# DeepFM forward pass: gathered embeddings, factorization-machine terms and a three-layer MLP

A Trainium2 kernel in raw Bass, and a series of changes to it. Each change is traced through the code, then its result is given.

The kernel scores 512 rows in four tiles of 128. Pool gathers the embedding rows of 26 fields as 13 chunks of two fields into the slots of `g`, and SP loads one late field of the last tile row by row. PE transposes each chunk, ACT rounds it to a high part and DVE subtracts to get a low part, so that each layer sums high and low products in PSUM. ACT also sums squares and DVE sums rows for the factorization-machine term, while the MLP of one tile runs between the chunks of the next. Counting semaphores order every step: `rows_in`, `late_in` and `late_pool_in` for landed rows, `xt_done`, `xhi_done` and `xlo_done` for the chunk pipeline, and `relu1a`, `relu1b` and `h1t_done` for the hidden layer.

## The inputs

The reference program's inputs, by name, type and shape:

~~~text
r_x_num: float32 [512, 13]
r_x_cat: int32 [512, 26]
L0_rec_bias: float32 [1]
L0_rec_w_num: float32 [13, 1]
L0_rec_lin_cat: float32 [26, 12500, 1]
L0_rec_v_num: float32 [13, 64]
L0_rec_v_cat: float32 [26, 12500, 64]
L0_rec_W1: float32 [1677, 1024]
L0_rec_b1: float32 [1024]
L0_rec_W2: float32 [1024, 512]
L0_rec_b2: float32 [512]
L0_rec_W3: float32 [512, 256]
L0_rec_b3: float32 [256]
L0_rec_Wo: float32 [256, 1]
L0_rec_bo: float32 [1]
~~~

## The kernel

This version passes the check below.

~~~python
from contextlib import ExitStack
import concourse.bass as bass
from concourse import mybir
P = 128
F32 = mybir.dt.float32
F32R = mybir.dt.float32r
BF16 = mybir.dt.bfloat16
I32 = mybir.dt.int32
ALU = mybir.AluOpType
ACT = mybir.ActivationFunctionType
AX = mybir.AxisListType
NUM = 13
FIELDS, VOCAB, K = 26, 12500, 64
ROW = K + 1
BATCH = 512
TILES = BATCH // P
LAST = TILES - 1
H1, H2, H3 = 1024, 512, 256
CHUNKS = FIELDS * K // P
GROUPS = (CHUNKS + 1) // 2
HALF = 512
QUARTER = 256
STACK = 32
NV = K + 2
NW0, NV0, NX0 = 0, H1, H1 + NV
NSEL0 = NX0 + BATCH
NCOLS = NSEL0 + P
NROWS = 16
W1_ITEMS, W2_ITEMS, W3_ITEMS = CHUNKS, (H1 // P) * H2 // H1, (H2 // P) * H3 // H1
ITEMS = W1_ITEMS + W2_ITEMS + W3_ITEMS
RING = 4
SLOTS = 3
LATE = 1
LATE_CHUNK = CHUNKS - 2
LATE0 = 2 * LATE_CHUNK + 2 - LATE
def chunks_of(j):
    return 2 * j, min(2 * j + 2, CHUNKS)
def deepfm_kernel(nc, x_cat, late_cat, table, numeric, row_consts, weights, out):
    with ExitStack() as ctx:
        def sb(name, shape, dt=F32):
            return ctx.enter_context(nc.sbuf_tensor(name, shape, dt))
        def ps(name, shape):
            return ctx.enter_context(nc.psum_tensor(name, shape, F32))
        def sem(name):
            return ctx.enter_context(nc.semaphore(name))
        cat = sb("cat", [P, TILES, FIELDS], I32)
        wrap = sb("wrap", [P, TILES * FIELDS])
        field_base = sb("field_base", [P, TILES, FIELDS], I32)
        rows = sb("rows", [P, TILES, FIELDS], I32)
        g = sb("g", [P, CHUNKS + 1, 2 * ROW])
        late_row = sb("late_row", [1, LATE * P], I32)
        ident = sb("ident", [P, P])
        ident_r = sb("ident_r", [P, P], F32R)
        raw = sb("raw", [P, RING, H1])
        w_hi = sb("w_hi", [P, ITEMS, H1], F32R)
        w_lo = sb("w_lo", [P, ITEMS, H1], F32R)
        num_r = sb("num_r", [P, NCOLS], F32R)
        consts = sb("consts", [P, H3 + 2])
        v_sq = sb("v_sq", [STACK, 1])
        x_hi = sb("x_hi", [P, SLOTS, P], F32R)
        x_lo = sb("x_lo", [P, SLOTS, P], F32R)
        h1t_hi = sb("h1t_hi", [P, H1 // P, P], F32R)
        h1t_lo = sb("h1t_lo", [P, H1 // P, P], F32R)
        h2t_hi = sb("h2t_hi", [P, H2 // P, P], F32R)
        h2t_lo = sb("h2t_lo", [P, H2 // P, P], F32R)
        junk_sq = sb("junk_sq", [P, 2 * P], BF16)
        junk_h3 = sb("junk_h3", [P, H3], BF16)
        junk_fm = sb("junk_fm", [P, K], BF16)
        field_sum = sb("field_sum", [P, 2, GROUPS, ROW])
        sq_sum = sb("sq_sum", [P, 2, GROUPS])
        num_terms = sb("num_terms", [P, TILES, NV + 2])
        lin_const = sb("lin_const", [P, 1])
        num_sq_half = sb("num_sq_half", [P, TILES])
        s_vec = sb("s_vec", [P, ROW])
        s_all = sb("s_all", [P, ROW])
        fm_a = sb("fm_a", [P, 1])
        fm_b = sb("fm_b", [P, 1])
        fm_c = sb("fm_c", [P, 1])
        fm = sb("fm", [P, TILES])
        deep = sb("deep", [P, TILES])
        hidden = sb("hidden", [P, NCOLS])
        h1 = hidden[:, 0:H1]
        h2 = hidden[:, H1:H1 + H2]
        x_sq = hidden[0:STACK, NX0:NX0 + BATCH]
        out_row = raw[0:1, 0, 0:BATCH]
        late_wrap = num_terms[:, :, :].rearrange("p t v -> p (t v)")[0:1, 0:LATE * P]
        acc1 = [ps(f"acc1_{i}", [P, HALF]) for i in range(2)]
        xt_ps = [ps(f"xt_ps{i}", [P, HALF]) for i in range(2)]
        ht_ps = [ps(f"ht_ps{i}", [P, HALF]) for i in range(2)]
        acc2 = ps("acc2", [P, HALF])
        acc3 = ps("acc3", [P, HALF])
        twin_ps = [ht_ps[0], ht_ps[1], acc2]
        quarter_ps = [ht_ps[0], ht_ps[1], xt_ps[1], acc1[0]]
        cat_in = [sem(f"cat_in{i}") for i in range(2)]
        late_cat_in = sem("late_cat_in")
        late_step = sem("late_step")
        late_ready = sem("late_ready")
        late_in = sem("late_in")
        late_pool_in = sem("late_pool_in")
        num_in = sem("num_in")
        consts_in = sem("consts_in")
        raw_in = [sem(f"raw_in{s}") for s in range(RING)]
        rows_in = [sem(f"rows_in{c}") for c in range(CHUNKS)]
        base_made = sem("base_made")
        zeros_made = sem("zeros_made")
        num_zeroed = sem("num_zeroed")
        ident_made = sem("ident_made")
        ident_r_made = sem("ident_r_made")
        index_step = sem("index_step")
        rows_ready = sem("rows_ready")
        hi_made = sem("hi_made")
        twin_made = sem("twin_made")
        lo_made = sem("lo_made")
        num_hi_made = sem("num_hi_made")
        num_lo_made = sem("num_lo_made")
        squares_made = sem("squares_made")
        num_ps = sem("num_ps")
        num_step = sem("num_step")
        xt_done = sem("xt_done")
        xhi_done = sem("xhi_done")
        xlo_done = sem("xlo_done")
        l1_done = sem("l1_done")
        l1_half0 = sem("l1_half0")
        squared = sem("squared")
        summed = sem("summed")
        relu1a = sem("relu1a")
        relu1b = sem("relu1b")
        h1t_done = sem("h1t_done")
        h1hi_done = sem("h1hi_done")
        h1lo_done = sem("h1lo_done")
        l2_done = sem("l2_done")
        relu2 = sem("relu2")
        relu2b = sem("relu2b")
        h2t_done = sem("h2t_done")
        h2hi_done = sem("h2hi_done")
        h2lo_done = sem("h2lo_done")
        l3_done = sem("l3_done")
        fm_step = sem("fm_step")
        fm_done = sem("fm_done")
        acc3_free = sem("acc3_free")
        deep_done = sem("deep_done")
        row_turned = sem("row_turned")
        result_done = sem("result_done")
        stored = sem("stored")
        block = ctx.enter_context(nc.Block())
        def quarter(q):
            return slice(q * QUARTER, (q + 1) * QUARTER)
        def xt(n):
            return xt_ps[n % 2][:, 0:P]
        def xt_rows(n):
            return xt_ps[n % 2][0:1, P:2 * P]
        def is_late(t, c):
            return t == LAST and c == LATE_CHUNK
        def slot_of(t, c):
            return CHUNKS if is_late(t, c) else c
        def slots_of(t, j):
            c0, c1 = chunks_of(j)
            return slice(c0, slot_of(t, c1 - 1) + 1, max(1, slot_of(t, c1 - 1) - c0))
        def embeddings(t, j):
            return g[:, slots_of(t, j), 1:1 + 2 * K]
        def linear(t, j):
            return g[:, slots_of(t, j), 0:2 * ROW:2 * ROW - 1]
        def chunk_landed(eng, t, c):
            if is_late(t, c):
                eng.wait_ge(late_in, 16 * LATE * P)
                if LATE == 1:
                    eng.wait_ge(late_pool_in, 16)
            else:
                eng.wait_ge(rows_in[c], 32 * (t + 1))
        @block.sync
        def _(sp):
            by_tile = x_cat.rearrange("(t p) f -> p t f", p=P)
            def weight(i):
                if i >= RING:
                    sp.wait_ge(lo_made, 2 * (i - RING + 1))
                sp.dma_start(raw[:, i % RING, :], weights[i]).then_inc(raw_in[i % RING], 16)
            def numeric_stacks(k0, k1):
                for k in range(k0, k1):
                    sp.dma_start(hidden[k * STACK:k * STACK + NROWS, :], numeric).then_inc(num_in, 16)
            sp.dma_start(cat[:, 0, :], x_cat[0:P, :]).then_inc(cat_in[0], 16)
            weight(0)
            weight(1)
            chunk_landed(sp, 0, 0)
            sp.dma_start(cat[:, 1:TILES, :], by_tile[:, 1:TILES, :]).then_inc(cat_in[1], 16)
            sp.dma_start(late_row[:, :], late_cat).then_inc(late_cat_in, 16)
            weight(2)
            chunk_landed(sp, 0, 1)
            weight(3)
            chunk_landed(sp, 0, 2)
            weight(4)
            weight(5)
            sp.wait_ge(num_zeroed, 1)
            numeric_stacks(0, 2)
            weight(6)
            numeric_stacks(2, 4)
            weight(7)
            sp.dma_start(consts[:, :], row_consts).then_inc(consts_in, 16)
            numbers = [sp.alloc_register(f"late_number{i}") for i in range(STACK)]
            def late_rows(first, end):
                for n in range(first, min(end, LATE * P)):
                    if n % STACK == 0:
                        sp.load(numbers, late_row[0:1, n:n + STACK])
                    a, p = 2 - LATE + n // P, n % P
                    sp.dma_start(g[p:p + 1, CHUNKS, a * ROW:(a + 1) * ROW],
                                 table[bass.ds(sp.snap(numbers[n % STACK]), 1), :]).then_inc(late_in, 16)
            sp.wait_ge(late_ready, LATE)
            for i in range(8, ITEMS):
                weight(i)
                late_rows(4 * (i - 8), 4 * (i - 7))
            late_rows(4 * (ITEMS - 8), LATE * P)
            flat = out.rearrange("b o -> o b")
            sp.wait_ge(result_done, LAST)
            sp.dma_start(flat[:, 0:LAST * P], out_row[:, 0:LAST * P]).then_inc(stored, 16)
            sp.wait_ge(result_done, TILES)
            sp.dma_start(flat[:, LAST * P:BATCH], out_row[:, LAST * P:BATCH]).then_inc(stored, 16)
            sp.wait_ge(stored, 32)
        @block.gpsimd
        def _(pool):
            pool.iota(field_base[:, :, :], [[0, TILES], [VOCAB, FIELDS]], base=0,
                      channel_multiplier=0).then_inc(base_made, 1)
            pool.memset(ident[:, :], 0.0).then_inc(zeros_made, 1)
            pool.wait_ge(zeros_made, 1)
            pool.affine_select(out=ident[:, :], in_=ident[:, :], compare_op=ALU.not_equal, fill=1.0,
                               base=0, pattern=[[-1, P]], channel_multiplier=1).then_inc(ident_made, 1)
            for t in range(TILES):
                if t < 2:
                    pool.wait_ge(rows_ready, t + 1)
                for c in range(CHUNKS):
                    late = is_late(t, c)
                    if t > 0 and not late:
                        pool.wait_ge(xt_done, (t - 1) * CHUNKS + c + 1)
                        if c % 2 == 0:
                            pool.wait_ge(squared, (t - 1) * GROUPS + c // 2 + 1)
                            pool.wait_ge(summed, 2 * ((t - 1) * GROUPS + c // 2 + 1))
                    for a in range(2 - LATE if late else 2):
                        pool.indirect_dma_start(
                            g[:, slot_of(t, c), a * ROW:(a + 1) * ROW], None, table,
                            bass.IndirectOffsetOnAxis(rows[:, t, 2 * c + a:2 * c + a + 1], 0))\
                            .then_inc(late_pool_in if late else rows_in[c], 16)
        @block.scalar
        def _(act):
            def high_part(i):
                act.wait_ge(raw_in[i % RING], 16 * (i // RING + 1))
                act.activation(w_hi[:, i, :], raw[:, i % RING, :], ACT.Copy).then_inc(hi_made, 1)
            def x_high(t, c):
                n = t * CHUNKS + c
                if n >= SLOTS:
                    act.wait_ge(l1_done, n - SLOTS + 1)
                act.wait_ge(xt_done, n + 1)
                act.activation(x_hi[:, n % SLOTS, :], xt(n), ACT.Copy).then_inc(xhi_done, 1)
            def squares(t, j):
                c0, c1 = chunks_of(j)
                for c in range(c0, c1):
                    chunk_landed(act, t, c)
                if j == 0 and t >= 2:
                    act.wait_ge(fm_done, t - 1)
                if t * GROUPS + j > 0:
                    act.wait_ge(squared, t * GROUPS + j)
                act.activation(junk_sq[:, 0:(c1 - c0) * P], embeddings(t, j), ACT.Square,
                               accum_out=sq_sum[:, t % 2, j:j + 1]).then_inc(squared, 1)
            def numeric_high():
                act.wait_ge(num_in, 64)
                act.activation(num_r[:, :], hidden[:, :], ACT.Copy).then_inc(num_hi_made, 1)
                act.activation(junk_h3[0:STACK, 0:K], hidden[0:STACK, NV0:NV0 + K], ACT.Square,
                               accum_out=v_sq[:, :]).then_inc(squares_made, 1)
            def numeric_squares():
                act.wait_ge(num_lo_made, 3)
                act.activation(x_sq, x_sq, ACT.Square).then_inc(squares_made, 1)
            def hidden1_relu(t):
                act.wait_ge(l1_half0, t + 1)
                act.activation(h1[:, 0:HALF], acc1[0][:, :], ACT.Relu).then_inc(relu1a, 1)
            def hidden1_high(t, a):
                act.wait_ge(h1t_done, 2 * t + a + 1)
                act.activation(h1t_hi[:, 4 * a:4 * a + 4, :], ht_ps[a][:, :], ACT.Copy)\
                   .then_inc(h1hi_done, 1)
            def hidden2_relu(t):
                act.wait_ge(l2_done, t + 1)
                act.activation(h2, acc2[:, :], ACT.Relu).then_inc(relu2, 1)
            def hidden2_high(t):
                act.wait_ge(h2t_done, t + 1)
                act.activation(h2t_hi[:, :, :], ht_ps[0][:, :], ACT.Copy).then_inc(h2hi_done, 1)
            act.wait_ge(ident_made, 1)
            act.activation(ident_r[:, :], ident[:, :], ACT.Copy).then_inc(ident_r_made, 1)
            high_part(0)
            high_part(1)
            for c in range(CHUNKS):
                x_high(0, c)
                if c + 2 <= W1_ITEMS + 1:
                    high_part(c + 2)
                if c % 2 or c == CHUNKS - 1:
                    squares(0, c // 2)
                if c == 7:
                    numeric_high()
                if c == 9:
                    numeric_squares()
            hidden1_relu(0)
            x_high(1, 0)
            high_part(15)
            x_high(1, 1)
            squares(1, 0)
            high_part(16)
            x_high(1, 2)
            high_part(17)
            x_high(1, 3)
            squares(1, 1)
            x_high(1, 4)
            hidden1_high(0, 0)
            hidden1_high(0, 1)
            x_high(1, 5)
            squares(1, 2)
            x_high(1, 6)
            hidden2_relu(0)
            x_high(1, 7)
            squares(1, 3)
            hidden2_high(0)
            for c in range(8, CHUNKS):
                x_high(1, c)
                if c % 2 or c == CHUNKS - 1:
                    squares(1, c // 2)
            for t in range(2, TILES):
                hidden1_relu(t - 1)
                x_high(t, 0)
                hidden1_high(t - 1, 0)
                hidden1_high(t - 1, 1)
                x_high(t, 1)
                squares(t, 0)
                x_high(t, 2)
                hidden2_relu(t - 1)
                x_high(t, 3)
                squares(t, 1)
                hidden2_high(t - 1)
                for c in range(4, CHUNKS):
                    x_high(t, c)
                    if c % 2 or c == CHUNKS - 1:
                        squares(t, c // 2)
            act.wait_ge(l1_half0, TILES)
            for q in range(2):
                act.activation(h1[:, quarter(q)], acc1[0][:, quarter(q)], ACT.Relu).then_inc(relu1a, 1)
            for q in range(4):
                act.wait_ge(h1t_done, 2 * LAST + q + 1)
                act.activation(h1t_hi[:, 2 * q:2 * q + 2, :], quarter_ps[q][:, 0:QUARTER], ACT.Copy)\
                   .then_inc(h1hi_done, 1)
            act.wait_ge(l2_done, TILES)
            act.activation(hidden[:, H1:H1 + QUARTER], acc2[:, 0:QUARTER], ACT.Relu).then_inc(relu2, 1)
            for a in range(2):
                act.wait_ge(h2t_done, TILES + a)
                act.activation(h2t_hi[:, 2 * a:2 * a + 2, :], ht_ps[a][:, 0:2 * P], ACT.Copy)\
                   .then_inc(h2hi_done, 1)
        @block.vector
        def _(dve):
            flat = cat[:, :, :].rearrange("p t f -> p (t f)")
            all_rows = rows[:, :, :].rearrange("p t f -> p (t f)")
            base = field_base[:, :, :].rearrange("p t f -> p (t f)")
            def row_numbers(cols, step):
                dve.tensor_scalar(wrap[:, cols], flat[:, cols], 0.0, float(VOCAB), ALU.is_lt, ALU.mult)\
                   .then_inc(index_step, 1)
                dve.wait_ge(index_step, step + 1)
                dve.scalar_tensor_tensor(wrap[:, cols], flat[:, cols], -float(VOCAB), wrap[:, cols],
                                         ALU.max, ALU.add).then_inc(index_step, 1)
                dve.wait_ge(index_step, step + 2)
                dve.wait_ge(base_made, 1)
                dve.scalar_tensor_tensor(all_rows[:, cols], wrap[:, cols], float(VOCAB - 1), base[:, cols],
                                         ALU.min, ALU.add).then_inc(rows_ready, 1)
            def late_row_numbers():
                dve.wait_ge(late_cat_in, 16)
                dve.tensor_scalar(late_wrap, late_row[:, :], 0.0, float(VOCAB), ALU.is_lt, ALU.mult)\
                   .then_inc(late_step, 1)
                dve.wait_ge(late_step, 1)
                dve.scalar_tensor_tensor(late_wrap, late_row[:, :], -float(VOCAB), late_wrap,
                                         ALU.max, ALU.add).then_inc(late_step, 1)
                dve.wait_ge(late_step, 2)
                for a in range(LATE):
                    cols = slice(a * P, (a + 1) * P)
                    dve.tensor_scalar(late_row[:, cols], late_wrap[:, cols], float(VOCAB - 1),
                                      float((LATE0 + a) * VOCAB), ALU.min, ALU.add).then_inc(late_ready, 1)
            def low_part(d):
                i, cols = d // 2, slice(d % 2 * HALF, (d % 2 + 1) * HALF)
                dve.wait_ge(twin_made, d + 1)
                dve.tensor_tensor(w_lo[:, i, cols], raw[:, i % RING, cols], twin_ps[d % 3][:, :],
                                  ALU.subtract).then_inc(lo_made, 1)
            def numeric_low(parts, cols):
                tile = num_r[parts, cols]
                dve.tensor_tensor(tile, hidden[parts, cols], tile.bitcast(F32), ALU.subtract)\
                   .then_inc(num_lo_made, 1)
            def numeric_terms():
                dve.wait_ge(num_ps, 1)
                terms = acc3[:, 0:TILES * (NV + 2)].rearrange("p (t v) -> p t v", t=TILES)
                dve.tensor_copy(num_terms[:, :, 0:NV + 1], terms[:, :, 0:NV + 1])\
                   .then_inc(acc3_free, 1)
                dve.wait_ge(consts_in, 16)
                dve.tensor_tensor(lin_const[:, :], consts[:, H3:H3 + 1], consts[:, H3 + 1:H3 + 2],
                                  ALU.add).then_inc(num_step, 1)
                dve.wait_ge(acc3_free, 1)
                dve.wait_ge(num_step, 1)
                dve.tensor_scalar(num_sq_half[:, :], num_terms[:, :, NV], -0.5, lin_const[:, :],
                                  ALU.mult, ALU.add).then_inc(num_step, 1)
                dve.wait_ge(num_step, 2)
                dve.tensor_tensor(num_terms[:, :, K], num_terms[:, :, K], num_sq_half[:, :],
                                  ALU.add).then_inc(num_step, 1)
            def x_low(t, c):
                n = t * CHUNKS + c
                dve.wait_ge(xhi_done, n + 1)
                dve.tensor_tensor(x_lo[:, n % SLOTS, :], xt(n), x_hi[:, n % SLOTS, :].bitcast(F32),
                                  ALU.subtract).then_inc(xlo_done, 1)
            def sums(t, j):
                for c in range(*chunks_of(j)):
                    chunk_landed(dve, t, c)
                dve.tensor_reduce(field_sum[:, t % 2, j, 0:K],
                                  embeddings(t, j).rearrange("p c (a k) -> p k c a", a=2),
                                  AX.XY, ALU.add).then_inc(summed, 1)
                dve.tensor_reduce(field_sum[:, t % 2, j, K:ROW], linear(t, j), AX.XY, ALU.add)\
                   .then_inc(summed, 1)
            def hidden1_relu(t):
                dve.wait_ge(l1_done, (t + 1) * CHUNKS)
                dve.tensor_scalar(h1[:, HALF:H1], acc1[1][:, :], 0.0, None, ALU.max).then_inc(relu1b, 1)
            def hidden1_low(t, a):
                dve.wait_ge(h1hi_done, 2 * t + a + 1)
                dve.tensor_tensor(h1t_lo[:, 4 * a:4 * a + 4, :],
                                  ht_ps[a][:, :].rearrange("p (c b) -> p c b", b=P),
                                  h1t_hi[:, 4 * a:4 * a + 4, :].bitcast(F32), ALU.subtract)\
                   .then_inc(h1lo_done, 1)
            def hidden2_low(t):
                dve.wait_ge(h2hi_done, t + 1)
                dve.tensor_tensor(h2t_lo[:, :, :], ht_ps[0][:, :].rearrange("p (c b) -> p c b", b=P),
                                  h2t_hi[:, :, :].bitcast(F32), ALU.subtract).then_inc(h2lo_done, 1)
            def interactions(t):
                dve.wait_ge(summed, 2 * (t + 1) * GROUPS)
                dve.tensor_reduce(s_vec[:, :], field_sum[:, t % 2, :, :].rearrange("p j k -> p k j"), AX.X,
                                  ALU.add).then_inc(fm_step, 1)
                dve.wait_ge(fm_step, 5 * t + 1)
                dve.tensor_tensor(s_all[:, :], s_vec[:, :], num_terms[:, t, 0:ROW], ALU.add)\
                   .then_inc(fm_step, 1)
                dve.wait_ge(squared, (t + 1) * GROUPS)
                dve.tensor_reduce(fm_b[:, :], sq_sum[:, t % 2, :], AX.X, ALU.add).then_inc(fm_step, 1)
                dve.wait_ge(fm_step, 5 * t + 3)
                dve.tensor_tensor_reduce(junk_fm[:, :], s_all[:, 0:K], s_all[:, 0:K], 0.5, 0.0,
                                         ALU.mult, ALU.add, fm_a[:, :]).then_inc(fm_step, 1)
                dve.scalar_tensor_tensor(fm_c[:, :], fm_b[:, :], -0.5, s_all[:, K:ROW],
                                         ALU.mult, ALU.add).then_inc(fm_step, 1)
                dve.wait_ge(fm_step, 5 * t + 5)
                dve.tensor_tensor(fm[:, t:t + 1], fm_c[:, :], fm_a[:, :], ALU.add).then_inc(fm_done, 1)
            def deep_sum(t):
                dve.wait_ge(l3_done, t + 1)
                dve.scalar_tensor_tensor(junk_h3[:, :], acc3[:, 0:H3], 0.0, consts[:, 0:H3],
                                         ALU.max, ALU.mult, accum_out=deep[:, t:t + 1])\
                   .then_inc(deep_done, 1)
            def result_row(t, n):
                dve.wait_ge(row_turned, t + 1)
                dve.tensor_copy(out_row[:, t * P:(t + 1) * P], xt_rows(n)).then_inc(result_done, 1)
            dve.wait_ge(cat_in[0], 16)
            row_numbers(slice(0, FIELDS), 0)
            dve.memset(hidden[:, :], 0.0).then_inc(num_zeroed, 1)
            low_part(0)
            low_part(1)
            for c in range(CHUNKS):
                x_low(0, c)
                if c == 2:
                    dve.wait_ge(cat_in[1], 16)
                    row_numbers(slice(FIELDS, TILES * FIELDS), 2)
                if c == 3:
                    late_row_numbers()
                low_part(2 * c + 2)
                low_part(2 * c + 3)
                if c % 2 or c == CHUNKS - 1:
                    sums(0, c // 2)
                if c == 7:
                    dve.wait_ge(num_hi_made, 1)
                    numeric_low(slice(2 * STACK, P), slice(0, NX0))
                if c == 8:
                    numeric_low(slice(STACK, 2 * STACK), slice(NX0, NCOLS))
                    numeric_low(slice(2 * STACK, 3 * STACK), slice(NX0, NCOLS))
                if c == 11:
                    numeric_terms()
            hidden1_relu(0)
            x_low(1, 0)
            low_part(28)
            low_part(29)
            x_low(1, 1)
            low_part(30)
            low_part(31)
            x_low(1, 2)
            low_part(32)
            low_part(33)
            x_low(1, 3)
            low_part(34)
            low_part(35)
            sums(1, 0)
            sums(1, 1)
            x_low(1, 4)
            dve.wait_ge(num_step, 3)
            interactions(0)
            hidden1_low(0, 0)
            hidden1_low(0, 1)
            x_low(1, 5)
            sums(1, 2)
            x_low(1, 6)
            x_low(1, 7)
            sums(1, 3)
            hidden2_low(0)
            x_low(1, 8)
            x_low(1, 9)
            sums(1, 4)
            x_low(1, 10)
            deep_sum(0)
            x_low(1, 11)
            sums(1, 5)
            x_low(1, 12)
            sums(1, 6)
            result_row(0, CHUNKS + 11)
            for t in range(2, TILES):
                hidden1_relu(t - 1)
                x_low(t, 0)
                hidden1_low(t - 1, 0)
                hidden1_low(t - 1, 1)
                x_low(t, 1)
                interactions(t - 1)
                sums(t, 0)
                x_low(t, 2)
                x_low(t, 3)
                sums(t, 1)
                hidden2_low(t - 1)
                x_low(t, 4)
                x_low(t, 5)
                sums(t, 2)
                x_low(t, 6)
                deep_sum(t - 1)
                x_low(t, 7)
                sums(t, 3)
                x_low(t, 8)
                result_row(t - 1, t * CHUNKS + 7)
                for c in range(9, CHUNKS):
                    x_low(t, c)
                    if c % 2 or c == CHUNKS - 1:
                        sums(t, c // 2)
            dve.wait_ge(l1_done, TILES * CHUNKS)
            for q in range(2, 4):
                dve.tensor_scalar(h1[:, quarter(q)], acc1[1][:, quarter(q - 2)], 0.0, None, ALU.max)\
                   .then_inc(relu1b, 1)
            for q in range(4):
                dve.wait_ge(h1hi_done, 2 * LAST + q + 1)
                dve.tensor_tensor(h1t_lo[:, 2 * q:2 * q + 2, :],
                                  quarter_ps[q][:, 0:QUARTER].rearrange("p (c b) -> p c b", b=P),
                                  h1t_hi[:, 2 * q:2 * q + 2, :].bitcast(F32), ALU.subtract)\
                   .then_inc(h1lo_done, 1)
            interactions(LAST)
            dve.wait_ge(l2_done, TILES + 1)
            dve.tensor_scalar(hidden[:, H1 + QUARTER:H1 + H2], xt_ps[0][:, 0:QUARTER], 0.0, None, ALU.max)\
               .then_inc(relu2b, 1)
            for a in range(2):
                dve.wait_ge(h2hi_done, TILES + a)
                dve.tensor_tensor(h2t_lo[:, 2 * a:2 * a + 2, :],
                                  ht_ps[a][:, 0:2 * P].rearrange("p (c b) -> p c b", b=P),
                                  h2t_hi[:, 2 * a:2 * a + 2, :].bitcast(F32), ALU.subtract)\
                   .then_inc(h2lo_done, 1)
            deep_sum(LAST)
            result_row(LAST, 1)
        @block.tensor
        def _(pe):
            halves = [(acc1[a], slice(a * HALF, (a + 1) * HALF)) for a in range(2)]
            pick = num_r[:, NSEL0:NCOLS]
            def twin(i):
                pe.wait_ge(hi_made, i + 1)
                for a in range(2):
                    d = 2 * i + a
                    if d >= 3:
                        pe.wait_ge(lo_made, d - 2)
                    pe.matmul(twin_ps[d % 3][:, :], ident_r[:, :], w_hi[:, i, a * HALF:(a + 1) * HALF],
                              start=True, stop=True).then_inc(twin_made, 1)
            def turn_rows(t, c):
                n = t * CHUNKS + c
                if n >= 2:
                    pe.wait_ge(xlo_done, n - 1)
                chunk_landed(pe, t, c)
                pe.transpose(xt(n), g[:, slot_of(t, c), 1:1 + P], ident[:, :]).then_inc(xt_done, 1)
            def layer1_a(t, c):
                n = t * CHUNKS + c
                if c == 0 and t > 0:
                    pe.wait_ge(relu1a, t)
                    pe.wait_ge(relu1b, t)
                pe.wait_ge(xhi_done, n + 1)
                for acc, w in halves:
                    pe.matmul(acc[:, :], x_hi[:, n % SLOTS, :], w_hi[:, c, w], start=(c == 0), stop=False)
            def layer1_b(t, c):
                n = t * CHUNKS + c
                if t == 0:
                    pe.wait_ge(lo_made, 2 * (c + 1))
                for acc, w in halves:
                    pe.matmul(acc[:, :], x_hi[:, n % SLOTS, :], w_lo[:, c, w], start=False, stop=False)
                pe.wait_ge(xlo_done, n + 1)
                for acc, w in halves:
                    mm = pe.matmul(acc[:, :], x_lo[:, n % SLOTS, :], w_hi[:, c, w], start=False, stop=False)
                mm.then_inc(l1_done, 1)
            def layer1_last(t):
                c = CHUNKS - 1
                n = t * CHUNKS + c
                if t == 0:
                    pe.wait_ge(lo_made, 2 * (c + 1))
                pe.wait_ge(xhi_done, n + 1)
                for a, (acc, w) in enumerate(halves):
                    pe.matmul(acc[:, :], x_hi[:, n % SLOTS, :], w_hi[:, c, w], start=False, stop=False)
                    pe.matmul(acc[:, :], x_hi[:, n % SLOTS, :], w_lo[:, c, w], start=False, stop=False)
                    if a == 0:
                        pe.wait_ge(xlo_done, n + 1)
                    pe.matmul(acc[:, :], x_lo[:, n % SLOTS, :], w_hi[:, c, w], start=False, stop=True)\
                        .then_inc(l1_half0 if a == 0 else l1_done, 1)
            def layer1_numeric(t):
                for acc, w in halves:
                    pe.matmul(acc[:, :], num_r[:, NX0 + t * P:NX0 + (t + 1) * P], num_r[:, w],
                              start=False, stop=False)
            def step(t, c):
                layer1_a(t, c)
                turn_rows(t, c + 1)
                layer1_b(t, c)
            def numeric_terms():
                pe.wait_ge(num_lo_made, 3)
                pe.wait_ge(squares_made, 2)
                for t in range(TILES):
                    at = t * (NV + 2)
                    pe.matmul(acc3[:, at:at + NV], num_r[:, NX0 + t * P:NX0 + (t + 1) * P],
                              num_r[:, NV0:NV0 + NV], start=True, stop=True)
                    mm = pe.matmul(acc3[:, at + NV:at + NV + 1], x_sq[:, t * P:(t + 1) * P], v_sq[:, :],
                                   start=True, stop=True)
                mm.then_inc(num_ps, 1)
            def turn_hidden1(t):
                for a, relu in enumerate((relu1a, relu1b)):
                    pe.wait_ge(relu, t + 1)
                    if t == 0:
                        pe.wait_ge(lo_made, 2 * ITEMS)
                    elif a == 0:
                        pe.wait_ge(h2lo_done, t)
                    else:
                        pe.wait_ge(h1lo_done, 2 * t)
                    for c in range(4):
                        mm = pe.transpose(ht_ps[a][:, c * P:(c + 1) * P],
                                          h1[:, a * HALF + c * P:a * HALF + (c + 1) * P], ident[:, :])
                    mm.then_inc(h1t_done, 1)
            def layer2(t, half):
                if half == 0:
                    if t > 0:
                        pe.wait_ge(relu2, t)
                    pe.matmul(acc2[:, :], pick, num_r[:, 0:H2], start=True, stop=False)
                chunks = [(c, W1_ITEMS + c // 2, slice(c % 2 * H2, (c % 2 + 1) * H2))
                          for c in range(4 * half, 4 * half + 4)]
                pe.wait_ge(h1hi_done, 2 * t + half + 1)
                for c, i, w in chunks:
                    pe.matmul(acc2[:, :], h1t_hi[:, c, :], w_hi[:, i, w], start=False, stop=False)
                    pe.matmul(acc2[:, :], h1t_hi[:, c, :], w_lo[:, i, w], start=False, stop=False)
                pe.wait_ge(h1lo_done, 2 * t + half + 1)
                for c, i, w in chunks:
                    mm = pe.matmul(acc2[:, :], h1t_lo[:, c, :], w_hi[:, i, w], start=False,
                                   stop=(c == H1 // P - 1))
                if half == 1:
                    mm.then_inc(l2_done, 1)
            def turn_hidden2(t):
                pe.wait_ge(relu2, t + 1)
                pe.wait_ge(h1lo_done, 2 * t + 1)
                for c in range(4):
                    mm = pe.transpose(ht_ps[0][:, c * P:(c + 1) * P], h2[:, c * P:(c + 1) * P],
                                      ident[:, :])
                mm.then_inc(h2t_done, 1)
            i3 = W1_ITEMS + W2_ITEMS
            def layer3_high(chunks):
                for c in chunks:
                    w = slice(c * H3, (c + 1) * H3)
                    pe.matmul(acc3[:, 0:H3], h2t_hi[:, c, :], w_hi[:, i3, w], start=False, stop=False)
                    pe.matmul(acc3[:, 0:H3], h2t_hi[:, c, :], w_lo[:, i3, w], start=False, stop=False)
            def layer3_low(chunks, last):
                for c in chunks:
                    mm = pe.matmul(acc3[:, 0:H3], h2t_lo[:, c, :], w_hi[:, i3, c * H3:(c + 1) * H3],
                                   start=False, stop=(last and c == H2 // P - 1))
                return mm
            def layer3_bias(t):
                if t == 0:
                    pe.wait_ge(acc3_free, 1)
                else:
                    pe.wait_ge(deep_done, t)
                pe.matmul(acc3[:, 0:H3], pick, num_r[:, H2:H2 + H3], start=True, stop=False)
            def layer3(t):
                layer3_bias(t)
                pe.wait_ge(h2hi_done, t + 1)
                layer3_high(range(4))
                pe.wait_ge(h2lo_done, t + 1)
                layer3_low(range(4), True).then_inc(l3_done, 1)
            def result_row(t, n):
                pe.wait_ge(fm_done, t + 1)
                pe.matmul(xt_rows(n), fm[:, t:t + 1], ident[:, :], start=True, stop=False)
                pe.wait_ge(deep_done, t + 1)
                pe.matmul(xt_rows(n), deep[:, t:t + 1], ident[:, :], start=False, stop=True)\
                    .then_inc(row_turned, 1)
            pe.wait_ge(ident_r_made, 1)
            twin(0)
            turn_rows(0, 0)
            for c in range(CHUNKS - 1):
                twin(c + 1)
                step(0, c)
                if c == 10:
                    numeric_terms()
                    layer1_numeric(0)
            twin(CHUNKS)
            layer1_last(0)
            turn_rows(1, 0)
            twin(14)
            step(1, 0)
            twin(15)
            step(1, 1)
            twin(16)
            step(1, 2)
            twin(17)
            step(1, 3)
            turn_hidden1(0)
            layer2(0, 0)
            step(1, 4)
            layer2(0, 1)
            step(1, 5)
            step(1, 6)
            turn_hidden2(0)
            step(1, 7)
            layer3(0)
            step(1, 8)
            layer1_numeric(1)
            step(1, 9)
            step(1, 10)
            layer1_a(1, 11)
            turn_rows(1, 12)
            pe.wait_ge(xlo_done, CHUNKS + 12)
            result_row(0, CHUNKS + 11)
            layer1_b(1, 11)
            layer1_last(1)
            for t in range(2, TILES):
                if t == 2:
                    pe.wait_ge(result_done, 1)
                turn_rows(t, 0)
                turn_hidden1(t - 1)
                layer2(t - 1, 0)
                step(t, 0)
                layer2(t - 1, 1)
                step(t, 1)
                step(t, 2)
                turn_hidden2(t - 1)
                step(t, 3)
                layer3(t - 1)
                step(t, 4)
                layer1_numeric(t)
                step(t, 5)
                step(t, 6)
                layer1_a(t, 7)
                turn_rows(t, 8)
                pe.wait_ge(xlo_done, t * CHUNKS + 8)
                result_row(t - 1, t * CHUNKS + 7)
                layer1_b(t, 7)
                pe.wait_ge(result_done, t)
                for c in range(8, CHUNKS - 1):
                    step(t, c)
                layer1_last(t)
            parts = [(acc2[:, 0:QUARTER], 0), (xt_ps[0][:, 0:QUARTER], QUARTER)]
            def part2(c, at):
                i, w0 = W1_ITEMS + c // 2, c % 2 * H2 + at
                return i, slice(w0, w0 + QUARTER)
            def part2_high(chunks, acc, at):
                for c in chunks:
                    i, w = part2(c, at)
                    pe.matmul(acc, h1t_hi[:, c, :], w_hi[:, i, w], start=False, stop=False)
                    pe.matmul(acc, h1t_hi[:, c, :], w_lo[:, i, w], start=False, stop=False)
            def part2_low(chunks, acc, at):
                for c in chunks:
                    i, w = part2(c, at)
                    mm = pe.matmul(acc, h1t_lo[:, c, :], w_hi[:, i, w], start=False,
                                   stop=(c == H1 // P - 1))
                return mm
            def turn_quarter(q):
                for c in range(2):
                    mm = pe.transpose(quarter_ps[q][:, c * P:(c + 1) * P],
                                      h1[:, (2 * q + c) * P:(2 * q + c + 1) * P], ident[:, :])
                mm.then_inc(h1t_done, 1)
            pe.wait_ge(relu2, LAST)
            for acc, at in parts:
                pe.matmul(acc, pick, num_r[:, at:at + QUARTER], start=True, stop=False)
            pe.wait_ge(h2lo_done, LAST)
            pe.wait_ge(relu1a, TILES)
            turn_quarter(0)
            pe.wait_ge(relu1a, TILES + 1)
            turn_quarter(1)
            pe.wait_ge(relu1b, TILES)
            turn_quarter(2)
            pe.wait_ge(h1hi_done, 2 * LAST + 1)
            for acc, at in parts:
                part2_high(range(0, 2), acc, at)
            pe.wait_ge(relu1b, TILES + 1)
            turn_quarter(3)
            pe.wait_ge(h1hi_done, 2 * LAST + 2)
            for acc, at in parts:
                part2_high(range(2, 4), acc, at)
            pe.wait_ge(h1lo_done, 2 * LAST + 2)
            for acc, at in parts:
                part2_low(range(0, 4), acc, at)
            pe.wait_ge(h1hi_done, 2 * LAST + 4)
            part2_high(range(4, 8), *parts[0])
            pe.wait_ge(h1lo_done, 2 * LAST + 4)
            part2_low(range(4, 8), *parts[0]).then_inc(l2_done, 1)
            part2_high(range(4, 8), *parts[1])
            pe.wait_ge(relu2, TILES)
            for c in range(2):
                mm = pe.transpose(ht_ps[0][:, c * P:(c + 1) * P], h2[:, c * P:(c + 1) * P], ident[:, :])
            mm.then_inc(h2t_done, 1)
            part2_low(range(4, 8), *parts[1]).then_inc(l2_done, 1)
            layer3_bias(LAST)
            pe.wait_ge(h2hi_done, TILES)
            layer3_high(range(0, 2))
            pe.wait_ge(relu2b, 1)
            for c in range(2):
                mm = pe.transpose(ht_ps[1][:, c * P:(c + 1) * P], h2[:, (2 + c) * P:(3 + c) * P], ident[:, :])
            mm.then_inc(h2t_done, 1)
            pe.wait_ge(h2lo_done, TILES)
            layer3_low(range(0, 2), False)
            pe.wait_ge(h2hi_done, TILES + 1)
            layer3_high(range(2, 4))
            pe.wait_ge(h2lo_done, TILES + 1)
            layer3_low(range(2, 4), True).then_inc(l3_done, 1)
            result_row(LAST, 1)
def kernel(r_x_num, r_x_cat, L0_rec_bias, L0_rec_w_num, L0_rec_lin_cat, L0_rec_v_num, L0_rec_v_cat,
           L0_rec_W1, L0_rec_b1, L0_rec_W2, L0_rec_b2, L0_rec_W3, L0_rec_b3, L0_rec_Wo, L0_rec_bo):
    import numpy as np
    import concourse.bacc as bacc
    from concourse.bass_utils import run_bass_kernel_spmd
    f32 = np.float32
    x_num, x_cat = np.asarray(r_x_num), np.ascontiguousarray(r_x_cat)
    W1, W2, W3 = np.asarray(L0_rec_W1), np.asarray(L0_rec_W2), np.asarray(L0_rec_W3)
    v_cat, lin_cat = np.asarray(L0_rec_v_cat), np.asarray(L0_rec_lin_cat)
    table = np.empty((FIELDS, VOCAB, ROW), f32)
    table[0::2, :, 1:], table[0::2, :, :1] = v_cat[0::2], lin_cat[0::2]
    table[1::2, :, :K], table[1::2, :, K:] = v_cat[1::2], lin_cat[1::2]
    table = table.reshape(FIELDS * VOCAB, ROW)
    numeric = np.zeros((NROWS, NCOLS), f32)
    numeric[:NUM, :H1] = W1[:NUM]
    numeric[NUM, :H1] = np.asarray(L0_rec_b1)
    numeric[NUM + 1, :H2] = np.asarray(L0_rec_b2)
    numeric[NUM + 1, H2:H2 + H3] = np.asarray(L0_rec_b3)
    numeric[:NUM, NV0:NV0 + K] = np.asarray(L0_rec_v_num)
    numeric[:NUM, NV0 + K:NV0 + K + 1] = np.asarray(L0_rec_w_num)
    numeric[:NUM, NX0:NSEL0] = x_num.T
    numeric[NUM, NX0:NSEL0] = 1.0
    numeric[NUM + 1, NSEL0:] = 1.0
    row_consts = np.empty((P, H3 + 2), f32)
    row_consts[:, :H3] = np.asarray(L0_rec_Wo)[:, 0]
    row_consts[:, H3] = np.asarray(L0_rec_bias)
    row_consts[:, H3 + 1] = np.asarray(L0_rec_bo)
    weights = np.concatenate([
        W1[NUM:].reshape(W1_ITEMS, P, H1),
        W2.reshape(W2_ITEMS, 2, P, H2).transpose(0, 2, 1, 3).reshape(W2_ITEMS, P, H1),
        W3.reshape(W3_ITEMS, 4, P, H3).transpose(0, 2, 1, 3).reshape(W3_ITEMS, P, H1)])
    late_cat = np.ascontiguousarray(x_cat[LAST * P:, LATE0:LATE0 + LATE].T).reshape(1, LATE * P)
    arrays = {"x_cat": x_cat, "late_cat": late_cat, "table": table, "numeric": numeric, "row_consts": row_consts,
              "weights": weights}
    nc = bacc.Bacc("TRN2", target_bir_lowering=False, num_devices=1)
    args = [nc.dram_tensor(f"in_{name}", a.shape, mybir.dt.from_np(a.dtype), kind="ExternalInput").ap()
            for name, a in arrays.items()]
    out = nc.dram_tensor("out", (BATCH, 1), F32, kind="ExternalOutput").ap()
    deepfm_kernel(nc, *args, out)
    r = run_bass_kernel_spmd(nc, [{f"in_{name}": a for name, a in arrays.items()}], core_ids=[0])
    return r.results[0]["out"]
~~~

## The check

Each version is built for the chip and then run in the instruction-level simulator with its race detector on. The run must end, and the outputs must be finite and agree with the reference within bounds. A version can fail by a data race (a PSUM bank conflict among them), a semaphore race, a deadlock, NaN or inf, wrong values, a read of memory that it has not written, or a refusal by the build. The simulator fills memory that was never written with NaN and refuses most reads of bytes that still belong to an earlier tile.

## Change 1, to the kernel above

~~~diff
--- before.py
+++ after.py
@@ -571,7 +571,7 @@
                 if n >= 2:
                     pe.wait_ge(xlo_done, n - 1)
                 chunk_landed(pe, t, c)
-                pe.transpose(xt(n), g[:, slot_of(t, c), 1:1 + P], ident[:, :]).then_inc(xt_done, 1)
+                pe.transpose(xt(n), g[:, c, 1:1 + P], ident[:, :]).then_inc(xt_done, 1)
             def layer1_a(t, c):
                 n = t * CHUNKS + c
                 if c == 0 and t > 0:
@@ -693,8 +693,9 @@
             for c in range(CHUNKS - 1):
                 twin(c + 1)
                 step(0, c)
-                if c == 10:
+                if c == 8:
                     numeric_terms()
+                if c == 9:
                     layer1_numeric(0)
             twin(CHUNKS)
             layer1_last(0)
@@ -752,6 +753,7 @@
                 for c in range(8, CHUNKS - 1):
                     step(t, c)
                 layer1_last(t)
+            turn_hidden1(LAST)
             parts = [(acc2[:, 0:QUARTER], 0), (xt_ps[0][:, 0:QUARTER], QUARTER)]
             def part2(c, at):
                 i, w0 = W1_ITEMS + c // 2, c % 2 * H2 + at
~~~

The change makes turn_rows read slot c of g for every tile, runs numeric_terms and layer1_numeric earlier in the first tile, and adds a turn_hidden1(LAST) call before the final tail. Two things are to be checked: whether slot c of g holds the rows that chunk_landed waited for at every (t, c), and whether relu1a, relu1b and h1t_done counts still match the data they guard in the tail.

With `LATE_CHUNK` = 11 and `LAST` = 3, the rows of (3, 11) go to slot `CHUNKS` = 13, and `chunk_landed(pe, 3, 11)` waits on `late_in` and `late_pool_in` for them. `turn_rows` now transposes slot 11, which still holds tile 2's rows. PE waited for those bytes in tile 2, so the read is ordered, but layer 1 receives the wrong rows. Only the comparison of outputs can show that.

ACT raises `relu1a` once for each of tiles 0 to 2. In the tail it reaches 4 after `quarter(0)`, columns 0 to 255 of `h1`, and 5 after `quarter(1)`, columns 256 to 511. `turn_hidden1(LAST)` passes `pe.wait_ge(relu, t + 1)` at 4 and issues four transposes over columns 0 to 511.

The third transpose reads columns 256 to 383 while ACT's second Relu may still be writing them in `hidden`. This is a data race. It is met during the run, before outputs are compared and before the call's increments of `h1t_done` mislead ACT's quarter waits.

Verdict: it fails with a data race.

Result: the version failed with a data race.

~~~text
RaceCondition: Single-core race (core 0)
READ(hidden) without proper synchronization with prior op WRITE(hidden) which is Activation instruction #119, but this READ is only synchronized with Activation instructions through #118.
Prior Instruction I-1741 : ACT Activation out=[dt.float32@hidden_set+256:[[1730, 128], [1, 256]]] in=[dt.float32@acc1_0_set+256:[[512, 128], [1, 256]], 0, 1, 0] func=ActivationFunctionType.Relu  update:S[relu1a]++1
Current Instruction I-3090 :  PE Matmult out=[dt.float32@ht_ps0_set+256:[[512, 128], [1, 128]]] in=[dt.float32@ident_set:[[128, 128], [1, 128]], dt.float32@hidden_set+256:[[1730, 128], [1, 128]]] start_tensor_calc=True stop_tensor_calc=True is_transpose=True tile_size=(128, 128) tile_position=(0, 0) 
~~~

## Change 2, to the kernel above

~~~diff
--- before.py
+++ after.py
@@ -31,8 +31,7 @@
 RING = 4
 SLOTS = 3
 LATE = 1
-LATE_CHUNK = CHUNKS - 2
-LATE0 = 2 * LATE_CHUNK + 2 - LATE
+LATE0 = FIELDS - LATE
 def chunks_of(j):
     return 2 * j, min(2 * j + 2, CHUNKS)
 def deepfm_kernel(nc, x_cat, late_cat, table, numeric, row_consts, weights, out):
@@ -47,7 +46,8 @@
         wrap = sb("wrap", [P, TILES * FIELDS])
         field_base = sb("field_base", [P, TILES, FIELDS], I32)
         rows = sb("rows", [P, TILES, FIELDS], I32)
-        g = sb("g", [P, CHUNKS + 1, 2 * ROW])
+        g = sb("g", [P, CHUNKS, 2 * ROW])
+        g_late = sb("g_late", [P, 1, 2 * ROW])
         late_row = sb("late_row", [1, LATE * P], I32)
         ident = sb("ident", [P, P])
         ident_r = sb("ident_r", [P, P], F32R)
@@ -149,19 +149,14 @@
             return xt_ps[n % 2][:, 0:P]
         def xt_rows(n):
             return xt_ps[n % 2][0:1, P:2 * P]
-        def is_late(t, c):
-            return t == LAST and c == LATE_CHUNK
-        def slot_of(t, c):
-            return CHUNKS if is_late(t, c) else c
-        def slots_of(t, j):
-            c0, c1 = chunks_of(j)
-            return slice(c0, slot_of(t, c1 - 1) + 1, max(1, slot_of(t, c1 - 1) - c0))
+        def rows_of(t, c0, c1):
+            return g_late[:, :, :] if t == LAST and c1 == CHUNKS else g[:, c0:c1, :]
         def embeddings(t, j):
-            return g[:, slots_of(t, j), 1:1 + 2 * K]
+            return rows_of(t, *chunks_of(j))[:, :, 1:1 + 2 * K]
         def linear(t, j):
-            return g[:, slots_of(t, j), 0:2 * ROW:2 * ROW - 1]
+            return rows_of(t, *chunks_of(j))[:, :, 0:2 * ROW:2 * ROW - 1]
         def chunk_landed(eng, t, c):
-            if is_late(t, c):
+            if t == LAST and c == CHUNKS - 1:
                 eng.wait_ge(late_in, 16 * LATE * P)
                 if LATE == 1:
                     eng.wait_ge(late_pool_in, 16)
@@ -201,7 +196,7 @@
                     if n % STACK == 0:
                         sp.load(numbers, late_row[0:1, n:n + STACK])
                     a, p = 2 - LATE + n // P, n % P
-                    sp.dma_start(g[p:p + 1, CHUNKS, a * ROW:(a + 1) * ROW],
+                    sp.dma_start(g_late[p:p + 1, 0, a * ROW:(a + 1) * ROW],
                                  table[bass.ds(sp.snap(numbers[n % STACK]), 1), :]).then_inc(late_in, 16)
             sp.wait_ge(late_ready, LATE)
             for i in range(8, ITEMS):
@@ -225,18 +220,18 @@
             for t in range(TILES):
                 if t < 2:
                     pool.wait_ge(rows_ready, t + 1)
-                for c in range(CHUNKS):
-                    late = is_late(t, c)
+                for c in range(CHUNKS - (LATE == 2 and t == LAST)):
+                    late = t == LAST and c == CHUNKS - 1
                     if t > 0 and not late:
                         pool.wait_ge(xt_done, (t - 1) * CHUNKS + c + 1)
                         if c % 2 == 0:
                             pool.wait_ge(squared, (t - 1) * GROUPS + c // 2 + 1)
                             pool.wait_ge(summed, 2 * ((t - 1) * GROUPS + c // 2 + 1))
-                    for a in range(2 - LATE if late else 2):
+                    for a in range(1 if late else 2):
                         pool.indirect_dma_start(
-                            g[:, slot_of(t, c), a * ROW:(a + 1) * ROW], None, table,
+                            rows_of(t, c, c + 1)[:, 0, a * ROW:(a + 1) * ROW], None, table,
                             bass.IndirectOffsetOnAxis(rows[:, t, 2 * c + a:2 * c + a + 1], 0))\
-                            .then_inc(late_pool_in if late else rows_in[c], 16)
+                            .then_inc(rows_in[c], 16)
         @block.scalar
         def _(act):
             def high_part(i):
@@ -571,7 +566,7 @@
                 if n >= 2:
                     pe.wait_ge(xlo_done, n - 1)
                 chunk_landed(pe, t, c)
-                pe.transpose(xt(n), g[:, slot_of(t, c), 1:1 + P], ident[:, :]).then_inc(xt_done, 1)
+                pe.transpose(xt(n), rows_of(t, c, c + 1)[:, 0, 1:1 + P], ident[:, :]).then_inc(xt_done, 1)
             def layer1_a(t, c):
                 n = t * CHUNKS + c
                 if c == 0 and t > 0:
@@ -848,7 +843,7 @@
         W1[NUM:].reshape(W1_ITEMS, P, H1),
         W2.reshape(W2_ITEMS, 2, P, H2).transpose(0, 2, 1, 3).reshape(W2_ITEMS, P, H1),
         W3.reshape(W3_ITEMS, 4, P, H3).transpose(0, 2, 1, 3).reshape(W3_ITEMS, P, H1)])
-    late_cat = np.ascontiguousarray(x_cat[LAST * P:, LATE0:LATE0 + LATE].T).reshape(1, LATE * P)
+    late_cat = np.ascontiguousarray(x_cat[LAST * P:, LATE0:].T).reshape(1, LATE * P)
     arrays = {"x_cat": x_cat, "late_cat": late_cat, "table": table, "numeric": numeric, "row_consts": row_consts,
               "weights": weights}
     nc = bacc.Bacc("TRN2", target_bir_lowering=False, num_devices=1)
~~~

The change moves the late field to the last chunk, gives it its own buffer g_late, selects buffers through rows_of, and has all of Pool's gathers increment rows_in. Two things are to be checked: whether rows_of gives writers and readers of each chunk the same buffer, and whether each semaphore that chunk_landed waits on for the last chunk of tile LAST reaches the awaited count.

`rows_of(3, 12, 13)` yields `g_late`; every other chunk and tile yields `g`. Pool's late gather fills columns 0 to 64, SP's 128 row loads fill columns 65 to 129, and PE, `embeddings(3, 6)` and `linear(3, 6)` read that same buffer. The first place holds.

`late_in` reaches 128 * 16 = 2048, as awaited. The late gather now raises `rows_in[12]`, which six gathers of tiles 0 to 2 bring to 96, and `late_pool_in` stays at 0. `if t > 0 and not late:` skips the waits for this gather, so the last `xt_done` count Pool has waited for is 38, PE's transpose of (2, 11). PE's wait for `rows_in[12]` >= 96 belongs to (2, 12), one transpose later.

The Trainium skill's DMA page says that a transfer's up to 16 engines finish independently and that a later transfer's increments can fill an earlier one's count. PE can therefore pass 96 with part of slot 12 not landed: a semaphore race. The unmet `late_pool_in` >= 16 would park the readers too, but only at tile 3's chunk 12, after this.

Verdict: it fails with a semaphore race.

Result: the version failed with a semaphore race.

~~~text
SemaphoreRace: Pool (I-1398) increments semaphore 125:rows_in12 from 96 to 112 and is not ordered after PE (I-2852)'s wait for it >= 96, which can be met by Pool (I-1296) (incremented it to 80), Pool (I-1299) (incremented it to 96) and also by Pool (I-1299) (incremented it to 96) and this update: on hardware the wait may pass after either.
~~~

## Change 3, to the kernel above

~~~diff
--- before.py
+++ after.py
@@ -31,8 +31,7 @@
 RING = 4
 SLOTS = 3
 LATE = 1
-LATE_CHUNK = CHUNKS - 2
-LATE0 = 2 * LATE_CHUNK + 2 - LATE
+LATE0 = FIELDS - LATE
 def chunks_of(j):
     return 2 * j, min(2 * j + 2, CHUNKS)
 def deepfm_kernel(nc, x_cat, late_cat, table, numeric, row_consts, weights, out):
@@ -47,7 +46,8 @@
         wrap = sb("wrap", [P, TILES * FIELDS])
         field_base = sb("field_base", [P, TILES, FIELDS], I32)
         rows = sb("rows", [P, TILES, FIELDS], I32)
-        g = sb("g", [P, CHUNKS + 1, 2 * ROW])
+        g = sb("g", [P, CHUNKS, 2 * ROW])
+        g_late = sb("g_late", [P, 1, 2 * ROW])
         late_row = sb("late_row", [1, LATE * P], I32)
         ident = sb("ident", [P, P])
         ident_r = sb("ident_r", [P, P], F32R)
@@ -149,19 +149,14 @@
             return xt_ps[n % 2][:, 0:P]
         def xt_rows(n):
             return xt_ps[n % 2][0:1, P:2 * P]
-        def is_late(t, c):
-            return t == LAST and c == LATE_CHUNK
-        def slot_of(t, c):
-            return CHUNKS if is_late(t, c) else c
-        def slots_of(t, j):
-            c0, c1 = chunks_of(j)
-            return slice(c0, slot_of(t, c1 - 1) + 1, max(1, slot_of(t, c1 - 1) - c0))
+        def rows_of(t, c0, c1):
+            return g_late[:, :, :] if t == LAST and c1 == CHUNKS else g[:, c0:c1, :]
         def embeddings(t, j):
-            return g[:, slots_of(t, j), 1:1 + 2 * K]
+            return rows_of(t, *chunks_of(j))[:, :, 1:1 + 2 * K]
         def linear(t, j):
-            return g[:, slots_of(t, j), 0:2 * ROW:2 * ROW - 1]
+            return rows_of(t, *chunks_of(j))[:, :, 0:2 * ROW:2 * ROW - 1]
         def chunk_landed(eng, t, c):
-            if is_late(t, c):
+            if t == LAST and c == CHUNKS - 1:
                 eng.wait_ge(late_in, 16 * LATE * P)
                 if LATE == 1:
                     eng.wait_ge(late_pool_in, 16)
@@ -201,7 +196,7 @@
                     if n % STACK == 0:
                         sp.load(numbers, late_row[0:1, n:n + STACK])
                     a, p = 2 - LATE + n // P, n % P
-                    sp.dma_start(g[p:p + 1, CHUNKS, a * ROW:(a + 1) * ROW],
+                    sp.dma_start(g_late[p:p + 1, 0, a * ROW:(a + 1) * ROW],
                                  table[bass.ds(sp.snap(numbers[n % STACK]), 1), :]).then_inc(late_in, 16)
             sp.wait_ge(late_ready, LATE)
             for i in range(8, ITEMS):
@@ -225,16 +220,16 @@
             for t in range(TILES):
                 if t < 2:
                     pool.wait_ge(rows_ready, t + 1)
-                for c in range(CHUNKS):
-                    late = is_late(t, c)
+                for c in range(CHUNKS - (LATE == 2 and t == LAST)):
+                    late = t == LAST and c == CHUNKS - 1
                     if t > 0 and not late:
                         pool.wait_ge(xt_done, (t - 1) * CHUNKS + c + 1)
                         if c % 2 == 0:
                             pool.wait_ge(squared, (t - 1) * GROUPS + c // 2 + 1)
                             pool.wait_ge(summed, 2 * ((t - 1) * GROUPS + c // 2 + 1))
-                    for a in range(2 - LATE if late else 2):
+                    for a in range(1 if late else 2):
                         pool.indirect_dma_start(
-                            g[:, slot_of(t, c), a * ROW:(a + 1) * ROW], None, table,
+                            rows_of(t, c, c + 1)[:, 0, a * ROW:(a + 1) * ROW], None, table,
                             bass.IndirectOffsetOnAxis(rows[:, t, 2 * c + a:2 * c + a + 1], 0))\
                             .then_inc(late_pool_in if late else rows_in[c], 16)
         @block.scalar
@@ -571,7 +566,7 @@
                 if n >= 2:
                     pe.wait_ge(xlo_done, n - 1)
                 chunk_landed(pe, t, c)
-                pe.transpose(xt(n), g[:, slot_of(t, c), 1:1 + P], ident[:, :]).then_inc(xt_done, 1)
+                pe.transpose(xt(n), rows_of(t, c, c + 1)[:, 0, 1:1 + P], ident[:, :]).then_inc(xt_done, 1)
             def layer1_a(t, c):
                 n = t * CHUNKS + c
                 if c == 0 and t > 0:
@@ -848,7 +843,7 @@
         W1[NUM:].reshape(W1_ITEMS, P, H1),
         W2.reshape(W2_ITEMS, 2, P, H2).transpose(0, 2, 1, 3).reshape(W2_ITEMS, P, H1),
         W3.reshape(W3_ITEMS, 4, P, H3).transpose(0, 2, 1, 3).reshape(W3_ITEMS, P, H1)])
-    late_cat = np.ascontiguousarray(x_cat[LAST * P:, LATE0:LATE0 + LATE].T).reshape(1, LATE * P)
+    late_cat = np.ascontiguousarray(x_cat[LAST * P:, LATE0:].T).reshape(1, LATE * P)
     arrays = {"x_cat": x_cat, "late_cat": late_cat, "table": table, "numeric": numeric, "row_consts": row_consts,
               "weights": weights}
     nc = bacc.Bacc("TRN2", target_bir_lowering=False, num_devices=1)
~~~

The change moves the late field to the last chunk, places that chunk's rows for tile LAST in a new buffer g_late, and selects between g and g_late through rows_of. Two things are to be checked: whether late_in and late_pool_in together cover both halves of g_late before any read, and whether rows_of, LATE0 and late_cat agree on the same chunk and field for every writer and reader.

SP writes `g_late[p:p + 1, 0, a * ROW:(a + 1) * ROW]` with a = 1, columns 65 to 129, in 128 DMAs of 16, so `late_in` totals 2048. Pool's one late gather, a = 0, fills columns 0 to 64 and raises `late_pool_in` to 16. `chunk_landed` at (3, 12) waits for 2048 and 16, both full totals, and the Trainium skill's DMA page says a full count means the data has landed. PE, ACT and DVE call it before reading. `g_late` serves one tile, so the late gather overwrites nothing and needs none of the waits it skips. `rows_in[12]` ends at 96, all from slot 12's gathers in tiles 0 to 2.

`rows_of` returns `g_late` only for `t == LAST and c1 == CHUNKS`. Pool and PE reach it with (12, 13), and `embeddings` and `linear` with `chunks_of(6)` = (12, 13); groups 0 to 5 give a `c1` of 12 or lower and use `g`. `LATE0` = 25 is chunk 12's second field: `late_cat` takes column 25, DVE adds 25 * `VOCAB`, and Pool uses column 24 of `rows`. All agree.

Verdict: it passes the check.

Result: the version passed the check.

## Change 4, on top of change 3

~~~diff
--- before.py
+++ after.py
@@ -566,7 +566,7 @@
                 if n >= 2:
                     pe.wait_ge(xlo_done, n - 1)
                 chunk_landed(pe, t, c)
-                pe.transpose(xt(n), rows_of(t, c, c + 1)[:, 0, 1:1 + P], ident[:, :]).then_inc(xt_done, 1)
+                pe.transpose(xt(n), g[:, c, 1:1 + P], ident[:, :]).then_inc(xt_done, 1)
             def layer1_a(t, c):
                 n = t * CHUNKS + c
                 if c == 0 and t > 0:
@@ -688,8 +688,9 @@
             for c in range(CHUNKS - 1):
                 twin(c + 1)
                 step(0, c)
-                if c == 10:
+                if c == 8:
                     numeric_terms()
+                if c == 9:
                     layer1_numeric(0)
             twin(CHUNKS)
             layer1_last(0)
@@ -747,6 +748,7 @@
                 for c in range(8, CHUNKS - 1):
                     step(t, c)
                 layer1_last(t)
+            turn_hidden1(LAST)
             parts = [(acc2[:, 0:QUARTER], 0), (xt_ps[0][:, 0:QUARTER], QUARTER)]
             def part2(c, at):
                 i, w0 = W1_ITEMS + c // 2, c % 2 * H2 + at
~~~

The change makes turn_rows read g at slot c for every tile, runs numeric_terms and layer1_numeric earlier in the first tile, and calls turn_hidden1(LAST) before the tail. Two things are to be checked: whether the added transposes keep h1t_done, relu1a and relu1b in step with their waiters, and whether g holds tile LAST's rows in every slot that turn_rows reads for that tile.

ACT's `hidden1_relu` runs for tiles 0 to 2, so `relu1a` stands at 3 when its tail begins. There `for q in range(2):` raises it to 4 with columns 0 to 255 of `h1` written, and to 5 with columns 256 to 511. `turn_hidden1(LAST)` waits for `relu1a` >= 4 and `h2lo_done` >= 3, then transposes blocks 0 to 3 of 128 columns each.

Blocks 2 and 3 lie in columns 256 to 511, which count 5 reports, and `pe.wait_ge(relu1a, TILES + 1)` comes only after the call. PE's read of block 2 in `hidden` is unordered with ACT's second Relu: a data race. The two increments of `h1t_done`, to 8, would then meet ACT's wait for q = 1 with `ht_ps[1]` holding columns from 512 on.

In tile 3, chunk 12's rows go to `g_late`, while `turn_rows` reads `g[:, c, 1:1 + P]`, where slot 12 keeps tile 2's rows. PE awaited those bytes in tile 2, so this second fault gives wrong values only, seen when outputs are compared. The race stops the run earlier.

Verdict: it fails with a data race.

Result: the version failed with a data race.

~~~text
RaceCondition: Single-core race (core 0)
READ(hidden) without proper synchronization with prior op WRITE(hidden) which is Activation instruction #119, but this READ is only synchronized with Activation instructions through #118.
Prior Instruction I-1739 : ACT Activation out=[dt.float32@hidden_set+256:[[1730, 128], [1, 256]]] in=[dt.float32@acc1_0_set+256:[[512, 128], [1, 256]], 0, 1, 0] func=ActivationFunctionType.Relu  update:S[relu1a]++1
Current Instruction I-3088 :  PE Matmult out=[dt.float32@ht_ps0_set+256:[[512, 128], [1, 128]]] in=[dt.float32@ident_set:[[128, 128], [1, 128]], dt.float32@hidden_set+256:[[1730, 128], [1, 128]]] start_tensor_calc=True stop_tensor_calc=True is_transpose=True tile_size=(128, 128) tile_position=(0, 0) 
~~~

## Change 5, on top of change 3

~~~diff
--- before.py
+++ after.py
@@ -96,7 +96,6 @@
         late_step = sem("late_step")
         late_ready = sem("late_ready")
         late_in = sem("late_in")
-        late_pool_in = sem("late_pool_in")
         num_in = sem("num_in")
         consts_in = sem("consts_in")
         raw_in = [sem(f"raw_in{s}") for s in range(RING)]
@@ -159,7 +158,7 @@
             if t == LAST and c == CHUNKS - 1:
                 eng.wait_ge(late_in, 16 * LATE * P)
                 if LATE == 1:
-                    eng.wait_ge(late_pool_in, 16)
+                    eng.wait_ge(rows_in[c], 32 * LAST + 16)
             else:
                 eng.wait_ge(rows_in[c], 32 * (t + 1))
         @block.sync
@@ -231,7 +230,7 @@
                         pool.indirect_dma_start(
                             rows_of(t, c, c + 1)[:, 0, a * ROW:(a + 1) * ROW], None, table,
                             bass.IndirectOffsetOnAxis(rows[:, t, 2 * c + a:2 * c + a + 1], 0))\
-                            .then_inc(late_pool_in if late else rows_in[c], 16)
+                            .then_inc(rows_in[c], 16)
         @block.scalar
         def _(act):
             def high_part(i):
~~~

The change removes late_pool_in, lets Pool's gather into g_late increment rows_in of the last chunk, and makes chunk_landed wait for 32 * LAST + 16 there. Two things are to be checked: whether that count together with late_in covers both halves of g_late, and whether the preceding tile's wait for 32 * LAST on the same semaphore can be met only by gathers into g.

`rows_in[12]` receives two gathers of 16 in each of tiles 0 to 2, 96 in all, and now 16 from the late gather, 112 in total. At (3, 12) `chunk_landed` waits for 32 * 3 + 16 = 112 and for 2048 on `late_in`, the sum of SP's 128 row loads. Both are full totals, so columns 0 to 64 and 65 to 129 of `g_late` have landed when the waits pass. The first place holds.

In tile 2, PE waits for `rows_in[12]` >= 96 inside `step(2, 11)` before it transposes slot 12 of `g`. The late gather skips the waits under `if t > 0 and not late:`; Pool's preceding chunk waited for `xt_done` >= 2 * 13 + 11 + 1 = 38, the transpose of (2, 11), which PE issues before that wait.

So the late gather's 16 can arrive while PE is still waiting for 96. The Trainium skill's DMA page says a later transfer's early engine completions can fill an earlier one's count. The wait can pass with part of tile 2's rows missing from slot 12: a semaphore race.

Verdict: it fails with a semaphore race.

Result: the version failed with a semaphore race.

~~~text
SemaphoreRace: Pool (I-1398) increments semaphore 124:rows_in12 from 96 to 112 and is not ordered after PE (I-2852)'s wait for it >= 96, which can be met by Pool (I-1296) (incremented it to 80), Pool (I-1299) (incremented it to 96) and also by Pool (I-1299) (incremented it to 96) and this update: on hardware the wait may pass after either.
~~~
